# A change to a kernel

A Trainium2 kernel in raw Bass. Each change is traced through the code before it is run; then its result is given, and at the end why.

## The inputs

From the reference program:

~~~python
kernel_name = 'mk_macaron_d1_jaxref_r8_6294f9'
~~~

The reference program's inputs, by name, type and shape:

~~~text
L0_attn_u: float32 [2, 1024, 512]
L0_attn_Lambda_ri: float32 [64, 2]
L0_attn_p_ri: float32 [64, 2]
L0_attn_q_ri: float32 [64, 2]
L0_attn_Vc_ri: float32 [64, 64, 2]
L0_attn_Ct_ri: float32 [1, 64, 2]
L0_attn_Bp: float32 [64, 1]
L0_attn_D: float32 [1]
L0_attn_log_step: float32 [1]
L0_ffn_gate_q: int32 [1376, 512]
L0_ffn_gate_scale: float32 [1376]
L0_ffn_gate_A: float32 [512, 32]
L0_ffn_gate_B: float32 [32, 1376]
L0_ffn_up_q: int32 [1376, 512]
L0_ffn_up_scale: float32 [1376]
L0_ffn_up_A: float32 [512, 32]
L0_ffn_up_B: float32 [32, 1376]
L0_ffn_down_q: int32 [512, 1376]
L0_ffn_down_scale: float32 [512]
L0_ffn_down_A: float32 [1376, 32]
L0_ffn_down_B: float32 [32, 512]
~~~

## The kernel

This version passes the check below. Parts that the changes do not touch are left out, as marked.

~~~python
from contextlib import ExitStack
import concourse.bass as bass
from concourse import mybir
ALU = mybir.AluOpType
ACT = mybir.ActivationFunctionType
F32, F16, I32 = mybir.dt.float32, mybir.dt.float16, mybir.dt.int32
P = 128
Q_ZERO, Q_STEP, LR_SCALE, EPS = 7.5, 0.005, 0.02, 1e-5
Z_SCALE = 2.0 ** 11
A_SCALE = B_SCALE = 2.0 ** 8
P_SCALE = 2.0 ** 4
H_SCALE = 2.0 ** 2
LR_OUT = LR_SCALE / (P_SCALE * B_SCALE)
CHUNKS = [(0, 2), (2, 5), (5, 8), (8, 11)]
def s4_macaron(nc, x_d, state_d, step_d, gq_d, uq_d, dq_d, scales_d, ds_d, a_d, b_d, da_d, db_d,
               omega_d, opk_d, tab_d, out_d):
    T, H = x_d.shape
    I = gq_d.shape[1]
    R = b_d.shape[0] // 4
    NS = state_d.shape[0]
    KH = H // P
    M = -(-I // P)
    LAST = I - (M - 1) * P
    SUBS = T // P
    TILES = T // 512
    TS = 4
    L = H
    rows = [P] * (M - 1) + [LAST]
# ... lines 29 to 31 left out
    def uses(n, m):
        return n * (EVEN if m % 2 == 0 else ODD) + m // 2
    with ExitStack() as ctx:
        def sb(name, shape, dt=F32):
# ... lines 36 to 42 stand in the diff
        DQ = (M + 1) // 2
# ... lines 44 to 52 stand in the diff
        scales = sb("scales", [P, 2, M])
        d_scale = sb("d_scale", [P, H])
# ... lines 55 to 60 stand in the diff
        veps = sb("veps", [P, TS, 1])
        rstd = sb("rstd", [P, TS, 1])
        minus_half = sb("minus_half", [P, SUBS])
        c_stats = sb("c_stats", [P, 6])
        c_meanvar = sb("c_meanvar", [P, 2])
        c_nmean = sb("c_nmean", [P, SUBS])
        c_bias = sb("c_bias", [P, SUBS])
        c_veps = sb("c_veps", [P, SUBS])
        c_rstd = sb("c_rstd", [P, SUBS])
        zs = sb("zs", [P, 2, H])
        z16 = sb("z16", [P, TS, 2, H], F16)
        p_stack = sb("p_stack", [P, 2, 2, 4, R], F16)
        ident = sb("ident", [P, P])
        ident16 = sb("ident16", [P, P], F16)
        state = sb("state", [NS, 9 + 2 * NS])
        lam, pv, lv, bp, vct = (state[:, 0:2], state[:, 2:4],
                                state[:, 4:8].rearrange("n (i c) -> n i c", i=2),
                                state[:, 8:9], state[:, 9:9 + 2 * NS].rearrange("n (c m) -> n c m", c=2))
        step_in = sb("step_in", [P, 2])
        nlam = sb("nlam", [NS, 2])
        a_step = sb("a_step", [NS, 3])
        rr = sb("rr", [NS, 2, 2])
        omega_im = sb("omega_im", [NS, L])
        w1 = sb("w1", [NS, 8])
        w2 = sb("w2", [NS, 8])
        vt = sb("vt", [NS, 2, 2])
# ... lines 87 to 90 left out
        ones = sb("ones", [1, P])
        k_max = sb("k_max", [1, 1])
        k_scale = sb("k_scale", [P, 2])
# ... lines 94 to 114 left out
        silu, h32 = parts(work, [(P, 2, 512)] * 2)
        b_raw, a_raw = parts(work, [(P, 2, I), (P, KH, 2 * R)])
        da_raw, db_raw = parts(hT, [(P, M, R), (P, H)], start=raw_at)
        den, dsq, res = parts(dq_raw, [(NS, 2, L), (NS, 2, L), (NS, 2, L)])
        tab, omega_re = parts(gq_raw, [(P, 2, KH, L), (NS, 2, L)])
        phase, ptmp, toep, dtmp, dsum, czT_low = parts(
            uq_raw, [(P, 2, KH, P), (P, 2, P), (P, L), (P, 2, H), (P, H), (P, TS * H)])
        czs, = parts(uq_raw, [(P, 2, H)])
        cz16, toep16, czT_high = parts(gq_raw, [(P, TS * H), (P, L), (P, TS * H)])
        cz16 = cz16.bitcast(F16).rearrange("p (j a h) -> p j a h", j=TS, a=2)
        czT = [t.bitcast(F16).rearrange("p (j a k t) -> p j a k t", j=TS, a=2, k=KH)
               for t in (czT_low, czT_high)]
        toep16 = toep16.bitcast(F16).rearrange("p (a m) -> p a m", a=2)
# ... lines 128 to 136 left out
        s_kin = sem("s4_inputs_loaded")
# ... lines 138 to 144 left out
        s_dcast = sem("down_cast")
# ... lines 146 to 150 left out
        s_dhi = sem("low_rank_down_hi_ready")
        s_dw = sem("low_rank_down_ready")
        s_k = sem("dve_s4_step")
        s_kp = sem("pool_s4_step")
# ... lines 155 to 160 stand in the diff
        s_phase = sem("s4_phase_ready")
        s_toep = sem("s4_toeplitz_mm")
        s_tcopy = sem("s4_toeplitz_copied")
        s_masked = sem("s4_toeplitz_masked")
        s_max = sem("s4_toeplitz_max")
        s_maxmm = sem("s4_max_everywhere")
        s_split = sem("s4_toeplitz_split")
        class Ffn:
            def __init__(self):
                def s(what):
                    return sem(f"ffn_{what}")
                def two(what):
                    return [s(f"{what}_{b}") for b in range(2)]
                self.agg, self.var, self.rstd = s("ln_aggregated"), s("ln_var"), s("ln_rstd")
                self.zs, self.zhi, self.z16 = s("zs"), s("z_hi"), s("z16")
                self.tp0, self.xT0 = s("first_x_transposed"), s("first_xT_ready")
                self.xT = [s(f"xT_sub{j}_ready") for j in range(4)]
# ... lines 178 to 184 stand in the diff
                self.d_mm, self.d_read = two("d_mm"), two("d_read")
                self.dl_mm, self.dsum, self.x_out = s("dl_mm"), s("dsum"), s("x_updated")
        f = Ffn()
        c_agg, c_var, c_rs, c_nb = (sem("conv_aggregated"), sem("conv_var"), sem("conv_rstd"),
                                    sem("conv_bias"))
        c_zs, c_zhi = sem("conv_zs"), sem("conv_z_hi")
        c_z16, c_z16_rest = sem("conv_first_z16"), sem("conv_other_z16")
        c_zT = [sem(f"conv_zT_{j}_ready") for j in range(2 * TS)]
# ... lines 193 to 199 stand in the diff
        def after(eng, semaphore, count):
            if not isinstance(count, int) or count > 0:
                eng.wait_ge(semaphore, count)
        def p_bank(n, j):
            return bank[4 + j % 3] if isinstance(n, int) and n == 0 else bank[1]
# ... lines 205 to 209 left out
        block = ctx.enter_context(nc.Block())
# ... lines 211 to 213 left out
        def _(sp):
# ... lines 215 to 226 left out
            sp.dma_start(da_raw, da_d).then_inc(s_lrd, 16)
            sp.dma_start(db_raw, db_d).then_inc(s_lrd, 16)
            sp.dma_start(d_scale[:, :], ds_d.partition_broadcast(P)).then_inc(s_lrd, 16)
            sp.dma_start(dq_raw[:, :, :],
                         dq_d[0:DQ * P, :].rearrange("(m p) h -> p m h", p=P)).then_inc(s_dq[0], 16)
            sp.dma_start(state[:, :], state_d).then_inc(s_kin, 16)
            sp.dma_start(omega_im[:, :], omega_d[2, :].partition_broadcast(NS)).then_inc(s_kin, 16)
            sp.dma_start(opk[:, :, :], opk_d).then_inc(s_kin, 16)
            sp.dma_start(X[:, 2 * TS:SUBS, :], x_v[:, 2 * TS:SUBS, :]).then_inc(s_xrest[1], 16)
            sp.wait_ge(s_dcast, DQ)
            sp.dma_start(dq_raw[:, 0:M - 1 - DQ, :],
                         dq_d[DQ * P:(M - 1) * P, :].rearrange("(m p) h -> p m h", p=P)).then_inc(s_dq[1], 16)
            sp.dma_start(dq_raw[0:LAST, M - 1 - DQ, :], dq_d[(M - 1) * P:I, :]).then_inc(s_dq[1], 16)
            sp.wait_ge(s_gcast, len(CHUNKS))
            sp.dma_start(tab, tab_d.rearrange("c (k p) m -> p c k m", p=P)).then_inc(s_tab, 16)
            sp.dma_start(omega_re, omega_d[0:2, :].partition_broadcast(NS)).then_inc(s_tab, 16)
            def transpose(n, what, j):
                cols = slice(j * P, (j + 1) * P)
                if what == "x":
                    sp.wait_ge(f.z16, n * TS + j + 1)
                    sp.sem_inc(s_released, 1)
                    sp.dma_start(xT[:, :, :, cols].rearrange("p a k t -> p (a k) t"),
                                 z16[:, j, :, :].rearrange("p a h -> p (a h)"), transpose=True)\
                        .then_inc(f.xT[j], 16)
                else:
                    sp.wait_ge(f.p_stack, n * TS + j + 1)
                    sp.wait_ge(f.ul_mm, n * M)
                    sp.sem_inc(s_released, 1)
                    sp.dma_start(PT[:, :, cols], p_stack[:, j % 2, :, :, :].rearrange("p g a r -> p (g a r)"),
                                 transpose=True).then_inc(f.PT[j % 2], 16)
# ... lines 257 to 280 left out
            with sp.Fori(0, SUBS) as s:
                sp.wait_ge(f.x_out, s + (SUBS + 1))
                sp.dma_start(out_v[:, bass.ds(s, 1), :], X[:, bass.ds(s, 1), :]).then_inc(s_out, 16)
            sp.wait_ge(s_out, 16 * SUBS)
        @block.gpsimd
        def _(pool):
            pool.memset(minus_half[:, :], -0.5).then_inc(s_const, 1)
            pool.memset(ones[:, :], 1.0).then_inc(s_const, 1)
            pool.memset(ident[:, :], 0.0).then_inc(s_const, 1)
            pool.memset(ident16[:, :], 0.0).then_inc(s_const, 1)
# ... lines 291 to 308 left out
            def link(ins):
                steps[0] += 1
                ins.then_inc(s_kp, 1)
                pool.wait_ge(s_kp, steps[0])
            def s4_norms_real():
                pool.wait_ge(s_kin, 48)
# ... lines 315 to 317 left out
                link(pool.tensor_scalar(a_step[:, 1:2], a_step[:, 0:1], 2.0, None, ALU.mult))
                link(pool.tensor_tensor(a_step[:, 2:3], nlam[:, 0:1], a_step[:, 1:2], ALU.subtract))
                pool.tensor_scalar(den[:, 0, :], omega_re[:, 0, :], a_step[:, 1:2], None, ALU.mult)
                pool.tensor_scalar(dsq[:, 0, :], omega_re[:, 1, :], nlam[:, 0:1], None, ALU.mult)
                link(pool.tensor_scalar(dsq[:, 1, :], omega_im[:, :], lam[:, 1:2], None, ALU.mult))
                link(pool.tensor_tensor(den[:, 0, :], den[:, 0, :], dsq[:, 0, :], ALU.add))
                link(pool.tensor_tensor(den[:, 0, :], den[:, 0, :], dsq[:, 1, :], ALU.add))
            def s4_norms_imag():
                pool.tensor_scalar(den[:, 1, :], omega_im[:, :], a_step[:, 2:3], None, ALU.mult)
                link(pool.tensor_scalar(dsq[:, 1, :], omega_re[:, 1, :], nlam[:, 1:2], None, ALU.mult))
                link(pool.tensor_tensor(den[:, 1, :], den[:, 1, :], dsq[:, 1, :], ALU.add))
                pool.tensor_tensor(dsq[:, 0, :], den[:, 0, :], den[:, 0, :], ALU.mult)
                link(pool.tensor_tensor(dsq[:, 1, :], den[:, 1, :], den[:, 1, :], ALU.mult))
# ... lines 331 to 335 left out
            pool.tensor_scalar(ub_w[:, :], b_raw[:, 1, :], B_SCALE, 0.0, ALU.mult, ALU.add).then_inc(s_bhi[1], 1)
            for c in range(1, len(CHUNKS)):
                cast_gate(c)
            for m in range(M):
                if m == DQ:
# ... lines 341 to 347 stand in the diff
            tile_rstds(1, range(3, TS))
            s4_norms_imag()
            with pool.Fori(2, TILES) as n:
# ... lines 351 to 358 left out
            def conv_low(i):
                b, j = i % 2, i % TS
                pool.wait_ge(c_zhi, i + 1)
                pool.tensor_tensor(cz16[:, j, 1, :], czs[:, b, :], cz16[:, j, 0, :], ALU.subtract)\
                    .then_inc(c_z16_rest, 1)
            conv_rstds(0, slice(0, SUBS - TS))
            pool.wait_ge(s_tcopy, 1)
            pool.affine_select(out=toep[:, 0:P], in_=toep[:, 0:P], compare_op=ALU.is_ge, fill=0.0, base=0,
                               pattern=[[1, P]], channel_multiplier=-1).then_inc(s_masked, 1)
            for i in range(TS, SUBS):
                conv_low(i)
                if i == 2 * TS - 1:
                    conv_rstds(1, slice(SUBS - TS, SUBS))
                if i - TS - 1 in LN_STEP:
                    q = LN_STEP[i - TS - 1]
                    ln_rstd(SUBS + q, q)
            with pool.Fori(TILES + 1, 2 * TILES) as n:
                tile_rstds(n)
        @block.scalar
        def _(act):
# ... lines 379 to 382 left out
            nc.scalar.activation(a_step[:, 0:1], step_in[0:NS, 0:1], ACT.Exp, scale=-1.0).then_inc(s_exp, 1)
            def p_high(n, j):
                act.wait_ge(f.p_mm, n * TS + j + 1)
                if isinstance(n, int) and n * TS + j < TS + 2:
                    after(act, f.p_t0, n * TS + j - 1)
                else:
                    act.wait_ge(f.PT[j % 2], (n - 1) * 32 + j // 2 * 16)
                for slot, part in ((0, 0), (3, 0), (2, 1)):
                    last = nc.scalar.activation(
                        p_stack[:, j % 2, :, slot, :],
                        p_bank(n, j)[:, part * 2 * R:(part + 1) * 2 * R].rearrange("p (g r) -> p g r", g=2),
                        ACT.Copy, scale=P_SCALE / (Z_SCALE * A_SCALE))
                last.then_inc(f.p_hi, 1)
            def p_out(j):
                act.wait_ge(f.p_t0, j + 1)
# ... lines 398 to 408 stand in the diff
                                     bank[bank_t][:, :].bitcast(F16).rearrange("p (a k t) -> p a k t", a=2, k=KH),
                                     ACT.Copy).then_inc(f.xT0, 1)
            def scaled(acc, g, m):
                return nc.scalar.activation(acc, acc, ACT.Copy, scale=scales[0:rows[m], g, m:m + 1])
            def h_high(n, m):
                b, r = m % 2, rows[m]
                act.wait_ge(f.h[b], uses(n, m) + 1)
                nc.scalar.activation(hT[0:r, m, 0, :], h32[0:r, b, :], ACT.Copy, scale=H_SCALE * LR_OUT)\
                    .then_inc(f.hhi[b], 1)
            def gate_silu(n, m):
                b, r = m % 2, rows[m]
                act.wait_ge(f.gl_mm, n * M + m + 1)
                after(act, f.h[b], uses(n, m))
                nc.scalar.activation(silu[0:r, b, :], gate_bank[b][0:r, :], ACT.Silu, scale=LR_OUT)\
                    .then_inc(f.silu[b], 1)
            def tile(n, more, s4=False):
                for m in range(M):
                    b, r = m % 2, rows[m]
# ... lines 427 to 432 left out
                    if m:
                        h_high(n, m - 1)
                    if isinstance(n, int) and n == 0 and m in (0, 2, 4):
# ... lines 436 to 449 stand in the diff
                act.wait_ge(c_nb, 1 + i // (SUBS - TS))
                if i >= 2:
                    wait_z16(act, i - 2)
                nc.scalar.activation(czs[:, b, :], X[:, i, :], ACT.Identity, bias=c_bias[:, i:i + 1],
                                     scale=c_rstd[:, i:i + 1]).then_inc(c_zs, 1)
                act.wait_ge(c_zs, i + 1)
                if i >= TS:
                    before = i - TS
                    act.wait_ge(c_zT[before % (2 * TS)], before // (2 * TS) * 16 + 16)
                nc.scalar.activation(cz16[:, j, 0, :], czs[:, b, :], ACT.Copy).then_inc(c_zhi, 1)
            def cast_up(c):
                act.wait_ge(s_q[c], 32)
                cols = slice(CHUNKS[c][0] * P, min(CHUNKS[c][1] * P, I))
                nc.scalar.activation(uw[:, :, cols], uq_raw[:, :, cols], ACT.Copy, bias=-Q_ZERO)\
# ... lines 464 to 468 left out
            nc.scalar.activation(gb_w[:, :], b_raw[:, 0, :], ACT.Copy, scale=B_SCALE).then_inc(s_bhi[0], 1)
# ... lines 470 to 491 left out
            with act.Fori(TILES + 1, 2 * TILES - 1) as n:
                tile(n, True)
            tile(2 * TILES - 1, False)
        @block.vector
        def _(dve):
# ... lines 497 to 504 left out
            def ln_apply(n, j, s):
                b, k = j % 2, n * TS + j
                after(dve, f.z16, k - 1)
                dve.wait_ge(f.rstd, k + 1)
                V.tensor_scalar(zs[:, b, :], at(s), meanvar[:, j, 0:1], rstd[:, j, :],
                                ALU.subtract, ALU.mult).then_inc(f.zs, 1)
                dve.wait_ge(f.zs, k + 1)
                if isinstance(n, int) and n == 1:
                    dve.wait_ge(f.tp0, j + 1)
                else:
                    after(dve, f.xT[j], (n - 1) * 16)
                V.tensor_copy(z16[:, j, 0, :], zs[:, b, :]).then_inc(f.zhi, 1)
                dve.wait_ge(f.zhi, k + 1)
                V.tensor_tensor(z16[:, j, 1, :], zs[:, b, :], z16[:, j, 0, :], ALU.subtract)\
                    .then_inc(f.z16, 1)
            def p_split(n, j):
                dve.wait_ge(f.p_hi, n * TS + j + 1)
                V.scalar_tensor_tensor(p_stack[:, j % 2, :, 1, :],
# ... lines 523 to 532 stand in the diff
                V.scalar_tensor_tensor(hT[0:r, m, 1, :], h32[0:r, b, :], H_SCALE * LR_OUT, hT[0:r, m, 0, :],
                                       ALU.mult, ALU.subtract).then_inc(f.hlo[b], 1)
            def down_read(n, j):
# ... lines 536 to 542 stand in the diff
                s = k - base * TS
# ... lines 544 to 550 stand in the diff
                if base == 0:
                    dve.drain()
                    V.bn_stats(c_stats[:, :], at(s))
                    dve.drain()
                    V.bn_aggr(c_meanvar[:, :], c_stats[:, :]).then_inc(c_agg, 1)
                    dve.wait_ge(c_agg, s + 1)
                    V.tensor_scalar(c_nmean[:, bass.ds(s, 1)], c_meanvar[:, 0:1], -1.0, None, ALU.mult)
                    V.tensor_scalar(c_veps[:, bass.ds(s, 1)], c_meanvar[:, 1:2], EPS, 1.0 / Z_SCALE ** 2,
                                    ALU.add, ALU.mult).then_inc(c_var, 1)
            def tile(n, base, more, s4=False):
                k0 = (n + 1) * TS
                x0 = k0 - base * TS
                for m in range(M):
                    b, r, k = m % 2, rows[m], uses(n, m)
                    dve.wait_ge(f.ul_mm, n * M + m + 1)
                    dve.wait_ge(f.silu[b], k + 1)
                    after(dve, f.hlo[b], k)
                    V.tensor_tensor(h32[0:r, b, :], silu[0:r, b, :], up_bank[b][0:r, :], ALU.mult)\
# ... lines 569 to 571 left out
                    if isinstance(n, int) and n == 0 and m == 1:
                        dve.wait_ge(s_xrest[0], 16)
                    if isinstance(n, int) and n == 0 and m == 2:
                        down_b()
                    if isinstance(n, int) and n == 0 and m == 4:
                        down_a()
                    if more and m in (1, 3, 6, 8):
                        j = (1, 3, 6, 8).index(m)
                        ln_stats(k0 + j, j, x0 + j)
                    if more and m in (5, 7):
                        j = (5, 7).index(m)
                        ln_apply(n + 1, j, x0 + j)
                    if s4:
# ... lines 585 to 591 left out
                            s4_roots()
                        if m in (6, 8):
                            s4_phase(m - 6, m - 4)
                h_low(n, M - 1)
# ... lines 596 to 626 stand in the diff
                dve.wait_ge(s_ahi, 1)
                V.scalar_tensor_tensor(a_w[:, :, 2 * R:4 * R], a_raw, A_SCALE, a_w[:, :, 0:2 * R],
                                       ALU.mult, ALU.subtract).then_inc(s_aw, 1)
            def low_rank_b(g):
                w, last = (gb_w, ub_w)[g], slice(3 * R, 4 * R)
                dve.wait_ge(s_bhi[g], 1)
                V.scalar_tensor_tensor(w[last, :], b_raw[last, g, :], B_SCALE, w[last, :],
                                       ALU.mult, ALU.subtract).then_inc(s_bw, 1)
            def down_b():
                dve.wait_ge(s_lrd, 48)
                last = slice(3 * R, 4 * R)
                V.tensor_scalar(d_scale[:, :], d_scale[:, :], 0.5 * Q_STEP / H_SCALE, None, ALU.mult)
                V.tensor_scalar(db_w[:, :], db_raw, B_SCALE, None, ALU.mult).then_inc(s_dhi, 1)
                dve.wait_ge(s_dhi, 1)
# ... lines 641 to 651 stand in the diff
                steps[0] += 1
                ins.then_inc(s_k, 1)
                dve.wait_ge(s_k, steps[0])
# ... lines 655 to 661 stand in the diff
                    V.tensor_scalar(vt[:, 0, :], rr[:, 1, :], li, None, ALU.mult)
                    link(V.tensor_scalar(vt[:, 1, :], rr[:, 0, :], li, None, ALU.mult))
                    V.scalar_tensor_tensor(w1[:, 2 * i:2 * i + 2], rr[:, 0, :], lr, vt[:, 0, :],
                                           ALU.mult, ALU.add)
                    link(V.scalar_tensor_tensor(w1[:, 4 + 2 * i:6 + 2 * i], rr[:, 1, :], lr, vt[:, 1, :],
                                                ALU.mult, ALU.subtract))
                V.tensor_scalar(w2[:, 0:4], w1[:, 4:8], -1.0, None, ALU.mult)
                V.tensor_copy(w2[:, 4:8], w1[:, 0:4])
            def s4_inverse(half):
                dve.wait_ge(s_den, 1)
                cols = slice(half * L // 2, (half + 1) * L // 2)
# ... lines 673 to 678 left out
            def product(o, ar, ai, br, bi):
# ... lines 680 to 682 left out
                link(V.tensor_tensor(cw[:, 15, :], ai, br, ALU.mult))
                V.tensor_tensor(cw[:, o, :], cw[:, 12, :], cw[:, 13, :], ALU.subtract)
                link(V.tensor_tensor(cw[:, o + 1, :], cw[:, 14, :], cw[:, 15, :], ALU.add))
            def s4_sums():
                dve.wait_ge(s_cauchy, 1)
                link(V.tensor_copy(cs[:, :, :], bank[5][:, 0:8 * KH].rearrange("p (k c) -> p k c", c=8)))
# ... lines 689 to 691 left out
                link(V.tensor_scalar(cw[:, 4, :], cw[:, 4, :], 1.0, None, ALU.add))
            def s4_roots():
                V.tensor_tensor(cw[:, 6, :], cw[:, 4, :], cw[:, 4, :], ALU.mult)
                link(V.tensor_tensor(cw[:, 7, :], cw[:, 5, :], cw[:, 5, :], ALU.mult))
                link(V.tensor_tensor(cw[:, 6, :], cw[:, 6, :], cw[:, 7, :], ALU.add))
                link(V.reciprocal(cw[:, 7, :], cw[:, 6, :]))
                V.tensor_tensor(cw[:, 8, :], cw[:, 4, :], cw[:, 7, :], ALU.mult)
                link(V.scalar_tensor_tensor(cw[:, 9, :], cw[:, 5, :], -1.0, cw[:, 7, :],
                                            ALU.mult, ALU.mult))
                product(10, cw[:, 2, :], cw[:, 3, :], cw[:, 8, :], cw[:, 9, :])
                V.tensor_tensor(cw[:, 0, :], cs[:, :, 0], cw[:, 10, :], ALU.subtract)
                link(V.tensor_tensor(cw[:, 1, :], cs[:, :, 4], cw[:, 11, :], ALU.subtract))
                link(V.tensor_scalar(cw[:, 2:4, :], cw[:, 0:2, :], 2.0 / (L * Z_SCALE), None, ALU.mult))
            def s4_phase(k0, k1):
                dve.wait_ge(s_tab, 32)
                for k in range(k0, k1):
                    at_r, at_i = cw[:, 2, k:k + 1], cw[:, 3, k:k + 1]
                    cos, sin = tab[:, 0, k, 0:P], tab[:, 1, k, 0:P]
                    V.tensor_scalar(ptmp[:, 0, :], sin, at_i, None, ALU.mult)
                    link(V.tensor_scalar(ptmp[:, 1, :], cos, at_i, None, ALU.mult))
                    V.scalar_tensor_tensor(phase[:, 0, k, :], cos, at_r, ptmp[:, 0, :], ALU.mult, ALU.add)
                    link(V.scalar_tensor_tensor(phase[:, 1, k, :], sin, at_r, ptmp[:, 1, :],
                                                ALU.mult, ALU.subtract))
# ... lines 715 to 717 left out
            def s4_diagonal():
# ... lines 719 to 721 left out
                V.scalar_tensor_tensor(toep[:, 0:P], ident[:, :], d_col[:, :], toep[:, 0:P],
                                       ALU.mult, ALU.add).then_inc(s_masked, 1)
            def s4_maximum():
                dve.wait_ge(s_masked, 2)
                V.tensor_reduce(k_max[:, :], toep[0:1, :], mybir.AxisListType.X, ALU.max,
# ... lines 727 to 733 stand in the diff
                V.tensor_tensor(toep16[:, 1, :], toep[:, :], toep16[:, 0, :], ALU.subtract).then_inc(s_split, 1)
            def conv_low(i):
                b, j = i % 2, i % TS
                dve.wait_ge(c_zhi, i + 1)
                V.tensor_tensor(cz16[:, j, 1, :], czs[:, b, :], cz16[:, j, 0, :], ALU.subtract)\
                    .then_inc(c_z16, 1)
            def conv_add(i):
                j = i % TS
                dve.wait_ge(c_mm[j], i // TS + 1)
                V.scalar_tensor_tensor(X[:, i, :], c_bank[j][:, :], k_scale[:, 0:1], X[:, i, :],
                                       ALU.mult, ALU.add).then_inc(c_out[j], 1)
# ... lines 745 to 751 left out
            p_split(0, 0)
            low_rank_b(0)
            p_split(0, 1)
# ... lines 755 to 757 left out
            p_split(0, 2)
            p_split(0, 3)
# ... lines 760 to 762 left out
            with dve.Fori(1, TILES - 1) as n:
                tile(n, 0, True)
            tile(TILES - 1, 0, False, s4=True)
            for i in range(SUBS):
                if i in LN_STEP:
                    q = LN_STEP[i]
                    dve.wait_ge(c_out[q], 1)
# ... lines 770 to 775 left out
            for j in range(TS):
                dve.wait_ge(c_out[j], SUBS // TS)
            tile(TILES, TILES, True)
            with dve.Fori(TILES + 1, 2 * TILES - 1) as n:
                tile(n, TILES, True)
            tile(2 * TILES - 1, TILES, False)
        @block.tensor
        def _(pe):
            mm = nc.tensor.matmul
            def x_transpose(j, k, bank_t):
                pe.wait_ge(f.z16, k + 1)
                after(pe, f.xT0, k - 1)
                dst = bank[bank_t][:, :].bitcast(F16).rearrange("p (a k t) -> p a k t", a=2, k=KH)
                for a in range(2):
                    for c in range(KH):
                        last = nc.tensor.transpose(dst[:, a, c, :], z16[:, j, a, c * P:(c + 1) * P],
                                                   ident16[:, :])
                last.then_inc(f.tp0, 1)
            def p_product(n, j):
                if isinstance(n, int) and n == 0:
                    pe.wait_ge(f.xT0, j + 1)
                else:
                    pe.wait_ge(f.xT[j], n * 16)
                if not (isinstance(n, int) and n == 0 and j < 3):
                    pe.wait_ge(f.p_stack, j - 2 if isinstance(n, int) and n == 0 else n * TS + j)
                for c in range(KH):
                    for a in range(2):
                        last = mm(p_bank(n, j)[:, 0:4 * R], xT[:, a, c, j * P:(j + 1) * P], a_w[:, c, :],
                                  start=(c == 0 and a == 0), stop=(c == KH - 1 and a == 1))
                last.then_inc(f.p_mm, 1)
            def p_transpose(j):
                pe.wait_ge(f.p_stack, j + 1)
                after(pe, f.PT0, j)
                for g in range(2):
# ... lines 810 to 847 stand in the diff
                    w, dst, done = ((gw, gate_bank[b], f.g_mm), (uw, up_bank[b], f.u_mm))[g]
# ... lines 849 to 857 stand in the diff
                        for a in range(2):
                            last = mm(dst[0:r, :], w[:, c, cols], xT[:, a, c, :],
                                      start=(c == 0 and a == 0), stop=(c == KH - 1 and a == 1))
                    last.then_inc(done, 1)
                def low_rank(g, m):
                    b, r, cols = m % 2, rows[m], slice(m * P, m * P + rows[m])
                    w, dst, done = ((gb_w, gate_bank[b], f.gl_mm), (ub_w, up_bank[b], f.ul_mm))[g]
                    pe.wait_ge((f.tg, f.tu)[g][b], uses(n, m) + 1)
                    if m == 0 and g == 0:
                        if isinstance(n, int) and n == 0:
                            pe.wait_ge(f.PT0, TS)
                        else:
                            for b_pt in range(2):
                                pe.wait_ge(f.PT[b_pt], n * 32)
                    if isinstance(n, int) and n == 0 and m == 0:
                        pe.wait_ge(s_bw, g + 1)
                    mm(dst[0:r, :], w[:, cols], PT[:, g, :], start=False, stop=True,
                       skip_group_check=True).then_inc(done, 1)
                started = first and n == 0
                for m in range(M):
                    for g in range(2):
                        if not (started and m == 0):
                            product(g, m)
                        if m:
                            low_rank(g, m - 1)
                    if s4 and m == 2:
# ... lines 884 to 922 stand in the diff
                    last = mm(bank[5][:, cols], res[:, 1, k * P:(k + 1) * P], w2[:, :], start=False, stop=True)
                last.then_inc(s_cauchy, 1)
            def toeplitz(n):
# ... lines 926 to 943 stand in the diff
                        last = mm(c_bank[j][:, c * P:L], czT[i // TS % 2][:, j, a, c, :],
                                  toep16[:, t, 0:L - c * P],
                                  start=(c == 0 and a == 0 and t == 0), stop=(c == KH - 1 and t == 1))
                last.then_inc(c_mm[j], 1)
            pe.wait_ge(s_ident, 2)
            def first_products(j):
                pe.wait_ge(f.xT0, j + 1)
                cols = slice(j * P, (j + 1) * P)
                for g, w in enumerate((gw, uw)):
                    pe.wait_ge((s_gcast, s_ucast)[g], 1)
                    for c in range(KH):
                        for a in range(2):
                            last = mm(bank[g][:, cols], w[:, c, 0:P], xT[:, a, c, cols],
                                      start=(j == 0 and c == 0 and a == 0), stop=(c == KH - 1 and a == 1),
                                      skip_group_check=True)
                    if j == TS - 1:
                        last.then_inc((f.g_mm, f.u_mm)[g], 1)
# ... lines 961 to 967 left out
            p_product(0, 0)
            p_product(0, 1)
            p_transpose(0)
            first_products(2)
            p_product(0, 2)
            p_transpose(1)
            p_product(0, 3)
# ... lines 975 to 991 left out
def kernel(**inputs):
# ... lines 993 to 997 left out
    H = a["L0_attn_u"].shape[-1]
    I = a["L0_ffn_gate_q"].shape[0]
    M = -(-I // P)
# ... lines 1001 to 1015 left out
    tab = _np.stack([_np.cos(angle), _np.sin(angle)]).astype(_np.float32)
# ... lines 1017 to 1040 left out
~~~

## The check

Each version is built for the chip and then run in the instruction-level simulator with its race detector on. The run must end, and the outputs must be finite and agree with the reference within bounds. A version can fail by a data race, a semaphore race, a deadlock, NaN or inf, wrong values, a read of memory that it has not written, or a refusal by the build. The simulator fills memory that was never written with NaN and refuses most reads of bytes that still belong to an earlier tile.

## Change 1, to the kernel above

~~~diff
--- before.py
+++ after.py
@@ -36,7 +36,9 @@
             return ctx.enter_context(nc.sbuf_tensor(name, shape, dt))
         def sem(name):
             return ctx.enter_context(nc.semaphore(name))
-        bank = [ctx.enter_context(nc.psum_tensor(f"bank{i}", [P, 512], F32)) for i in range(8)]
+        bank = [ctx.enter_context(nc.psum_tensor(f"bank{i}", [P, 512], F32)) for i in range(4)]
+        down_acc = [ctx.enter_context(nc.psum_tensor(f"down_acc{b}", [P, 2, 512], F32)) for b in range(2)]
+        bank += [down_acc[b][:, h, :] for b in range(2) for h in range(2)]
         X = sb("X", [P, SUBS, H])
         gq_raw = sb("gq_raw", [P, KH, I], I32)
         uq_raw = sb("uq_raw", [P, KH, I], I32)
@@ -44,9 +46,10 @@
         dq_raw = sb("dq_raw", [P, DQ, H], I32)
         gw = sb("gw", [P, KH, I], F16)
         uw = sb("uw", [P, KH, I], F16)
-        dw = sb("dw", [P, M, H], F16)
+        HH = H // 2
+        HALF = HH + 2 * R
+        dw = sb("dw", [P, M, 2, HALF], F16)
         a_w = sb("a_w", [P, KH, 4 * R], F16)
-        da_w = sb("da_w", [P, M, 4, R], F16)
         gb_w = sb("gb_w", [P, I], F16)
         ub_w = sb("ub_w", [P, I], F16)
         db_w = sb("db_w", [P, H], F16)
@@ -55,6 +58,7 @@
         xT = sb("xT", [P, 2, KH, 512], F16)
         PT = sb("PT", [P, 2, 512], F16)
         PdT = sb("PdT", [P, 512], F16)
+        pd_stack = sb("pd_stack", [P, 2, 4, R], F16)
         hT = sb("hT", [P, M, 2, 512], F16)
         stats = sb("stats", [P, 6])
         meanvar = sb("meanvar", [P, TS, 2])
@@ -155,6 +159,7 @@
         s_den = sem("s4_norms_ready")
         s_inverse = sem("s4_inverses_ready")
         s_bmm = sem("s4_b_mm")
+        s_bread = sem("s4_b_copied")
         s_exp = sem("s4_step_exp")
         s_res = sem("s4_resolvents_ready")
         s_cauchy = sem("s4_cauchy_mm")
@@ -178,7 +183,8 @@
                 self.p_mm, self.p_hi, self.p_stack = s("p_mm"), s("p_hi"), s("p_stack")
                 self.p_t0, self.PT0 = s("first_p_transposed"), s("first_PT_ready")
                 self.PT = two("PT_ready")
-                self.pd_mm, self.pd_hi, self.pd_out = s("pd_mm"), s("pd_hi"), s("pd_ready")
+                self.pd_mm, self.pd_hi, self.pd_stack = s("pd_mm"), s("pd_hi"), s("pd_stack")
+                self.pd_t, self.pd_out = s("pd_transposed"), s("PdT_ready")
                 self.g_mm, self.gl_mm, self.u_mm, self.ul_mm = s("g_mm"), s("gl_mm"), s("u_mm"), s("ul_mm")
                 self.tg, self.tu = two("gate_scaled"), two("up_scaled")
                 self.silu, self.h, self.hhi, self.hlo = two("silu"), two("h"), two("hhi"), two("hlo")
@@ -193,7 +199,7 @@
         c_mm = [sem(f"conv_mm_{j}") for j in range(TS)]
         c_out = [sem(f"conv_out_{j}") for j in range(TS)]
         gate_bank, up_bank = (bank[0], bank[2]), (bank[1], bank[3])
-        c_bank = [bank[4], bank[5], bank[2], bank[3]]
+        c_bank = bank[4:8]
         AHEAD = TS + 2
         LN_STEP = {TS - 1 + 2 * q: q for q in range(TS)}
         P_STEP = {2 * TS + 2 * q: q for q in range(TS)}
@@ -341,7 +347,8 @@
                     tile_rstds(1, range(0, 2))
                 if m in (0, DQ):
                     pool.wait_ge(s_dq[m // DQ], 16 if m == 0 else 32)
-                pool.tensor_scalar(dw[0:rows[m], m, :], dq_raw[0:rows[m], m % DQ, :], -Q_ZERO, 1.0,
+                pool.tensor_scalar(dw[0:rows[m], m, :, 0:HH],
+                                   dq_raw[0:rows[m], m % DQ, :].rearrange("p (c h) -> p c h", c=2), -Q_ZERO, 1.0,
                                    ALU.add, ALU.mult).then_inc(s_dcast, 1)
             tile_rstds(1, range(2, 3))
             s4_norms_real()
@@ -398,11 +405,19 @@
                 nc.scalar.activation(PT[:, :, j * P:(j + 1) * P],
                                      bank[7][:, 0:P].bitcast(F16).rearrange("p (a t) -> p a t", a=2),
                                      ACT.Copy).then_inc(f.PT0, 1)
-            def pd_high(n):
-                act.wait_ge(f.pd_mm, n + 1)
-                after(act, f.dl_mm, n * TS)
-                nc.scalar.activation(PdT[:, :], bank[2][:, :], ACT.Copy,
-                                     scale=1.0 / (H_SCALE * A_SCALE)).then_inc(f.pd_hi, 1)
+            def pd_high(n, j):
+                k = n * TS + j
+                act.wait_ge(f.pd_mm, k + 1)
+                after(act, f.pd_t, k - 1)
+                for slot, col in ((0, 0), (3, 0), (2, R)):
+                    last = nc.scalar.activation(pd_stack[:, j % 2, slot, :], down_acc[j % 2][:, 0, HH + col:HH + col + R],
+                                                ACT.Copy, scale=1.0 / (H_SCALE * A_SCALE))
+                last.then_inc(f.pd_hi, 1)
+            def pd_copy(n, j):
+                act.wait_ge(f.pd_t, n * TS + j + 1)
+                after(act, f.dl_mm, n * TS + j)
+                nc.scalar.activation(PdT[:, j * P:(j + 1) * P], bank[3][:, 0:P // 2].bitcast(F16), ACT.Copy)\
+                    .then_inc(f.pd_out, 1)
             def x_out(j, k, bank_t):
                 act.wait_ge(f.tp0, k + 1)
                 nc.scalar.activation(xT[:, :, :, j * P:(j + 1) * P],
@@ -436,14 +451,19 @@
                         cast_up(1 + m // 2)
                 gate_silu(n, M - 1)
                 h_high(n, M - 1)
-                pd_high(n)
-                if more:
-                    for j in range(TS):
+                for j in range(TS):
+                    pd_high(n, j)
+                    pd_copy(n, j)
+                    if more:
                         p_high(n + 1, j)
+                    if s4 and j == 1:
+                        act.wait_ge(s_toep, 1)
+                        nc.scalar.activation(toep[:, :], bank[0][:, :], ACT.Copy).then_inc(s_tcopy, 1)
+                    if s4 and j == 2:
+                        for i in range(2):
+                            conv_norm(i)
                 if s4:
-                    act.wait_ge(s_toep, 1)
-                    nc.scalar.activation(toep[:, :], bank[2][:, :], ACT.Copy).then_inc(s_tcopy, 1)
-                    for i in range(AHEAD):
+                    for i in range(2, AHEAD):
                         conv_norm(i)
             def conv_norm(i):
                 b, j = i % 2, i % TS
@@ -523,10 +543,11 @@
                                        p_bank(n, j)[:, 0:2 * R].rearrange("p (g r) -> p g r", g=2),
                                        P_SCALE / (Z_SCALE * A_SCALE), p_stack[:, j % 2, :, 0, :],
                                        ALU.mult, ALU.subtract).then_inc(f.p_stack, 1)
-            def pd_split(n):
-                dve.wait_ge(f.pd_hi, n + 1)
-                V.scalar_tensor_tensor(PdT[R:2 * R, :], bank[2][R:2 * R, :], 1.0 / (H_SCALE * A_SCALE),
-                                       PdT[R:2 * R, :], ALU.mult, ALU.subtract).then_inc(f.pd_out, 1)
+            def pd_split(n, j):
+                dve.wait_ge(f.pd_hi, n * TS + j + 1)
+                V.scalar_tensor_tensor(pd_stack[:, j % 2, 1, :], down_acc[j % 2][:, 0, HH:HH + R],
+                                       1.0 / (H_SCALE * A_SCALE), pd_stack[:, j % 2, 0, :],
+                                       ALU.mult, ALU.subtract).then_inc(f.pd_stack, 1)
             def h_low(n, m):
                 b, r = m % 2, rows[m]
                 dve.wait_ge(f.hhi[b], uses(n, m) + 1)
@@ -536,7 +557,8 @@
                 b, k = j % 2, n * TS + j
                 dve.wait_ge(f.d_mm[b], n * 2 + j // 2 + 1)
                 after(dve, f.dsum, k - 1)
-                V.tensor_tensor(dtmp[:, b, :], bank[4 + b][:, :], d_scale[:, :], ALU.mult)\
+                V.tensor_tensor(dtmp[:, b, :].rearrange("p (c h) -> p c h", c=2), down_acc[b][:, :, 0:HH],
+                                d_scale[:, :].rearrange("p (c h) -> p c h", c=2), ALU.mult)\
                     .then_inc(f.d_read[b], 1)
             def down_add(n, j, base):
                 b, k = j % 2, n * TS + j
@@ -544,7 +566,7 @@
                 dve.wait_ge(f.dl_mm, k + 1)
                 after(dve, f.x_out, k)
                 dve.wait_ge(f.d_read[b], n * 2 + j // 2 + 1)
-                V.scalar_tensor_tensor(dsum[:, :], bank[6][:, :], 0.5 * LR_SCALE / B_SCALE,
+                V.scalar_tensor_tensor(dsum[:, :], bank[2][:, :], 0.5 * LR_SCALE / B_SCALE,
                                        dtmp[:, b, :], ALU.mult, ALU.add).then_inc(f.dsum, 1)
                 dve.wait_ge(f.dsum, k + 1)
                 V.tensor_tensor(at(s), at(s), dsum[:, :], ALU.add).then_inc(f.x_out, 1)
@@ -596,31 +618,31 @@
                 if more:
                     for j in (2, 3):
                         ln_apply(n + 1, j, x0 + j)
-                pd_split(n)
-                if more:
-                    p_split(n + 1, 0)
-                    p_split(n + 1, 1)
-                down_read(n, 0)
-                if more:
-                    p_split(n + 1, 2)
-                down_add(n, 0, base)
-                if more:
-                    p_split(n + 1, 3)
-                down_read(n, 1)
-                down_add(n, 1, base)
+                for j in (0, 1):
+                    pd_split(n, j)
+                    if more:
+                        p_split(n + 1, j)
+                    down_read(n, j)
+                    down_add(n, j, base)
                 if s4:
                     s4_diagonal()
                     s4_maximum()
-                    for i in range(TS):
-                        conv_low(i)
-                        if i == 1:
-                            s4_split()
                 if isinstance(n, int) and n == 0:
                     s4_vectors()
                     s4_inverse(0)
                 for j in (2, 3):
+                    pd_split(n, j)
+                    if more:
+                        p_split(n + 1, j)
                     down_read(n, j)
                     down_add(n, j, base)
+                    if s4 and j == 2:
+                        s4_split()
+                        conv_low(0)
+                        conv_low(1)
+                if s4:
+                    conv_low(2)
+                    conv_low(3)
             def low_rank_a():
                 dve.wait_ge(s_lr, 16)
                 V.tensor_scalar(a_w[:, :, 0:2 * R], a_raw, A_SCALE, None, ALU.mult).then_inc(s_ahi, 1)
@@ -641,11 +663,9 @@
                 V.scalar_tensor_tensor(db_w[last, :], db_raw[last, :], B_SCALE, db_w[last, :],
                                        ALU.mult, ALU.subtract)
             def down_a():
-                for slot in (0, 1, 3):
-                    hi = V.tensor_scalar(da_w[:, :, slot, :], da_raw, A_SCALE, None, ALU.mult)
-                hi.then_inc(s_dhi, 1)
+                V.tensor_scalar(dw[:, :, 0, HH:HH + R], da_raw, A_SCALE, None, ALU.mult).then_inc(s_dhi, 1)
                 dve.wait_ge(s_dhi, 2)
-                V.scalar_tensor_tensor(da_w[:, :, 2, :], da_raw, A_SCALE, da_w[:, :, 0, :],
+                V.scalar_tensor_tensor(dw[:, :, 0, HH + R:HALF], da_raw, A_SCALE, dw[:, :, 0, HH:HH + R],
                                        ALU.mult, ALU.subtract).then_inc(s_dw, 1)
             steps = [0]
             def link(ins):
@@ -655,7 +675,7 @@
             def s4_vectors():
                 dve.wait_ge(s_kin, 48)
                 dve.wait_ge(s_bmm, 1)
-                V.tensor_copy(rr[:, :, 0], bank[7][0:NS, 0:2])
+                V.tensor_copy(rr[:, :, 0], bank[0][0:NS, 0:2]).then_inc(s_bread, 1)
                 link(V.tensor_copy(rr[:, :, 1], pv))
                 for i in range(2):
                     lr, li = lv[:, i, 0:1], lv[:, i, 1:2]
@@ -727,7 +747,7 @@
                                 apply_absolute_value=True).then_inc(s_max, 1)
             def s4_split():
                 dve.wait_ge(s_maxmm, 1)
-                link(V.tensor_scalar(k_scale[:, 0:1], bank[3][:, 0:1], 1e-30, 2.0 ** -13, ALU.max, ALU.mult))
+                link(V.tensor_scalar(k_scale[:, 0:1], bank[1][:, 0:1], 1e-30, 2.0 ** -13, ALU.max, ALU.mult))
                 link(V.reciprocal(k_scale[:, 1:2], k_scale[:, 0:1]))
                 link(V.tensor_scalar(toep[:, :], toep[:, :], k_scale[:, 1:2], None, ALU.mult))
                 link(V.tensor_copy(toep16[:, 0, :], toep[:, :]))
@@ -810,38 +830,37 @@
                     last = nc.tensor.transpose(bank[7][:, g * P // 2:(g + 1) * P // 2].bitcast(F16),
                                                p_stack[:, j % 2, g, :, :].rearrange("p a r -> p (a r)"), ident16[:, :])
                 last.then_inc(f.p_t0, 1)
-            def pd_product(n, half):
-                if half == 0:
-                    pe.wait_ge(f.silu[M % 2], uses(n, M - 2) + 1)
-                    pe.wait_ge(f.hlo[0], uses(n, M - 3) + 1)
-                    pe.wait_ge(f.hlo[1], uses(n, M - 4) + 1)
-                for m in (range(0, DQ), range(DQ, M))[half]:
-                    if m >= M - 2:
-                        pe.wait_ge(f.hlo[m % 2], uses(n, m) + 1)
+            def h_ready(n, m):
+                if m in (0, 1):
+                    pe.wait_ge(f.hlo[m], uses(n, M - 3 - m) + 1)
+                if m >= M - 2:
+                    pe.wait_ge(f.hlo[m % 2], uses(n, m) + 1)
+            def down_pass(n, j, c, blocks):
+                b, width = j % 2, (HALF, HH)[c]
+                if c == 0 and blocks[0] == 0:
+                    after(pe, f.d_read[b], n * 2 + j // 2)
+                for m in blocks:
+                    if j == 0 and c == 0:
+                        h_ready(n, m)
+                        if isinstance(n, int) and n == 0:
+                            pe.wait_ge(s_dcast, m + 1)
                     for a in range(2):
-                        last = mm(bank[2][:, :], da_w[0:rows[m], m, :, :].rearrange("p a r -> p (a r)"),
-                                  hT[0:rows[m], m, a, :], start=(m == 0 and a == 0),
+                        last = mm(down_acc[b][:, c, 0:width], hT[0:rows[m], m, a, j * P:(j + 1) * P],
+                                  dw[0:rows[m], m, c, 0:width], start=(m == 0 and a == 0),
                                   stop=(m == M - 1 and a == 1))
-                if half:
-                    last.then_inc(f.pd_mm, 1)
+                if blocks[-1] == M - 1:
+                    last.then_inc((f.pd_mm, f.d_mm[b])[c], 1)
+            def pd_transpose(n, j):
+                pe.wait_ge(f.pd_stack, n * TS + j + 1)
+                after(pe, f.pd_out, n * TS + j)
+                nc.tensor.transpose(bank[3][:, 0:P // 2].bitcast(F16),
+                                    pd_stack[:, j % 2, :, :].rearrange("p a r -> p (a r)"), ident16[:, :])\
+                    .then_inc(f.pd_t, 1)
             def down_low(n, j):
-                pe.wait_ge(f.pd_out, n + 1)
+                pe.wait_ge(f.pd_out, n * TS + j + 1)
                 after(pe, f.dsum, n * TS + j)
-                mm(bank[6][:, :], PdT[:, j * P:(j + 1) * P], db_w[:, :], start=True, stop=True)\
+                mm(bank[2][:, :], PdT[:, j * P:(j + 1) * P], db_w[:, :], start=True, stop=True)\
                     .then_inc(f.dl_mm, 1)
-            def down_half(n, j, half):
-                b = j % 2
-                if half == 0:
-                    after(pe, f.d_read[b], n * 2 + j // 2)
-                for m in (range(0, DQ), range(DQ, M))[half]:
-                    if j == 0 and isinstance(n, int) and n == 0:
-                        pe.wait_ge(s_dcast, m + 1)
-                    for a in range(2):
-                        last = mm(bank[4 + b][:, :], hT[0:rows[m], m, a, j * P:(j + 1) * P],
-                                  dw[0:rows[m], m, :], start=(m == 0 and a == 0),
-                                  stop=(m == M - 1 and a == 1))
-                if half:
-                    last.then_inc(f.d_mm[b], 1)
             def tile(n, more, s4=False, first=False):
                 def product(g, m):
                     b, r, cols = m % 2, rows[m], slice(m * P, m * P + rows[m])
@@ -849,9 +868,10 @@
                     after(pe, (f.silu, f.h)[g][b], uses(n, m))
                     if m == 0 and g == 1:
                         pe.wait_ge(f.p_stack, n * TS + TS)
-                    if first and m == 1 and g == 0 and n != 0:
-                        for out_read in c_out:
-                            pe.wait_ge(out_read, SUBS // TS)
+                    if m == 0 and g == 0 and not (isinstance(n, int) and n == 0):
+                        pe.wait_ge(s_bread, 1)
+                    if m == 1 and g == 0:
+                        after(pe, f.dsum, n * TS)
                     if isinstance(n, int) and n == 0:
                         pe.wait_ge((s_gcast, s_ucast)[g], 1 + sum(m >= m1 for _, m1 in CHUNKS))
                     for c in range(KH):
@@ -884,39 +904,35 @@
                         cauchy(n)
                 if isinstance(n, int) and n == 0:
                     pe.wait_ge(s_dw, 1)
-                    pe.wait_ge(s_kin, 48)
-                    for c in range(2):
-                        last = mm(bank[7][0:NS, c:c + 1], vct[:, c, :], bp, start=True, stop=True)
-                    last.then_inc(s_bmm, 1)
-                pd_product(n, 0)
-                for g in range(2):
-                    low_rank(g, M - 1)
-                down_half(n, 0, 0)
-                pd_product(n, 1)
-                if more:
-                    p_product(n + 1, 0)
-                if more:
-                    p_product(n + 1, 1)
-                down_half(n, 0, 1)
-                down_low(n, 0)
-                down_half(n, 1, 0)
-                if more:
-                    p_product(n + 1, 2)
-                if s4:
-                    toeplitz(n)
-                down_half(n, 1, 1)
-                down_low(n, 1)
-                if more:
-                    p_product(n + 1, 3)
-                for j in (2, 3):
-                    down_half(n, j, 0)
-                    down_half(n, j, 1)
-                    down_low(n, j)
+                if first and n != 0:
+                    for out_read in c_out:
+                        pe.wait_ge(out_read, SUBS // TS)
+                EARLY = range(0, M - 2)
+                LATE = range(M - 2, M)
+                for j in range(TS):
+                    down_pass(n, j, 0, EARLY)
+                    if j == 0:
+                        for g in range(2):
+                            low_rank(g, M - 1)
+                    down_pass(n, j, 0, LATE)
+                    if more:
+                        p_product(n + 1, j)
+                    if j == 0 and isinstance(n, int) and n == 0:
+                        pe.wait_ge(s_kin, 48)
+                        for c in range(2):
+                            last = mm(bank[0][0:NS, c:c + 1], vct[:, c, :], bp, start=True, stop=True)
+                        last.then_inc(s_bmm, 1)
+                    if s4 and j == 1:
+                        toeplitz(n)
+                    down_pass(n, j, 1, EARLY)
                     if s4 and j == 2:
                         toeplitz_max()
+                    pd_transpose(n, j)
+                    down_pass(n, j, 1, LATE)
+                    down_low(n, j)
             def cauchy(n):
                 pe.wait_ge(s_res, 1)
-                pe.wait_ge(f.d_read[1], n * 2)
+                pe.wait_ge(f.d_read[0], n * 2)
                 for k in range(KH):
                     cols = slice(8 * k, 8 * k + 8)
                     mm(bank[5][:, cols], res[:, 0, k * P:(k + 1) * P], w1[:, :], start=True, stop=False)
@@ -926,18 +942,18 @@
                 pe.wait_ge(s_phase, 1)
                 for k in range(KH):
                     for c in range(2):
-                        last = mm(bank[2][:, :], phase[:, c, k, :], tab[:, c, k, :],
+                        last = mm(bank[0][:, :], phase[:, c, k, :], tab[:, c, k, :],
                                   start=(k == 0 and c == 0), stop=(k == KH - 1 and c == 1))
                 last.then_inc(s_toep, 1)
             def toeplitz_max():
                 pe.wait_ge(s_const, 4)
                 pe.wait_ge(s_max, 1)
-                mm(bank[3][:, 0:1], ones[:, :], k_max[:, :], start=True, stop=True).then_inc(s_maxmm, 1)
+                mm(bank[1][:, 0:1], ones[:, :], k_max[:, :], start=True, stop=True).then_inc(s_maxmm, 1)
             def conv_product(i):
                 j = i % TS
                 pe.wait_ge(c_zT[i % (2 * TS)], i // (2 * TS) * 16 + 16)
-                if i < 2:
-                    pe.wait_ge(f.d_read[i], 2 * TILES)
+                if i < TS:
+                    pe.wait_ge(f.d_read[i // 2], 2 * TILES)
                 after(pe, c_out[j], i // TS)
                 for c in range(KH):
                     for a, t in (0, 0), (1, 0), (0, 1):
~~~

### Trace

1. Hunks in order.
 - Banks 4–7 become `down_acc[b][:, h, :]`, two two-bank tensors.
 - `dw` becomes [P, M, 2, HALF], `da_w` goes, `pd_stack` is new.
 - `s_bread`, `pd_stack` and `pd_t` semaphores are new.
 - `c_bank` moves from 4, 5, 2, 3 to 4..7.
 - Pool's down cast writes `dw[..., 0:HH]`.
 - ACT: `pd_high(n, j)`, `pd_copy`, a new tail order, Toeplitz copy from bank 0.
 - DVE: `pd_split(n, j)`, two-bank `down_read`, `down_add` from bank 2, a new tail order, `down_a` into `dw`, `s4_vectors` from bank 0, `k_scale` from bank 1.
 - PE: `down_pass`, `pd_transpose`, `down_low` to bank 2, new product waits, s_bmm and Toeplitz in bank 0, maximum in bank 1, conv waits.

2. Sizes. CHUNKS gives M = 11, so DQ = 6. Banks are 512 wide, so H = 512, HH = 256 and KH = 4. Four stacked slots fill 128 rows, so R = 32 and HALF = 320. `dw` is 11·2·320·2 = 14080 bytes; the old `dw` plus `da_w` was 11264 + 2816 = 14080. Growth is 512 bytes for `pd_stack`. PSUM is 4 + 2·2 = 8 banks. Output widths 320 and 256 each start at a bank base and stay inside one 2 KiB bank, as the Trainium skill's PSUM page demands of a matmul.

3. Who writes `dw`? Pool fills 0:HH of both halves per m, with `s_dcast` waited as m + 1 in j = 0, c = 0. DVE fills 256:288 and 288:320 of half 0 in `down_a`; PE waits `s_dw` before the first pass. The Pool and DVE bytes are disjoint. Half 1 is read only to width HH, so its unwritten tail is never touched. Closed.

4. Values. `pd_stack` slots 0 and 3 take the hi product, slot 2 the `HH + R` column (low part of da), slot 1 the fp32 value minus slot 0. The old `da_w` order was hi, hi, lo, hi with a residual in rows R:2R; `db_w` keeps its residual in the last group. After the transpose, rows of `PdT` match. Scale 1/(H_SCALE·A_SCALE) is unchanged.

5. `h_ready` for M = 11: m = 0 waits `hlo[0]` for block 8, m = 1 waits `hlo[1]` for block 7; EARLY is 0..8, so evens to 8 and odds to 7 are covered. LATE waits blocks 9 and 10. Does EARLY hang before `low_rank(g, 10)`? Block 8 needs only low rank through 9, already issued in the loop. LATE needs block 10, whose low-rank matmuls precede it. No cycle.

6. Are banks 0–3 free in the tail? `hlo` of 9 and 10 means h has been computed, so gate and up reads of all four banks are over. `p_product(n+1, 0)` in bank 1, s_bmm in bank 0, `down_low` in bank 2 and `pd_transpose` in bank 3 all follow LATE of j = 0 on PE, whose matmuls the skill's TensorE page says run in program order. The next tile's bank 2 write waits `f.dsum` at n·TS; bank 3 is covered because `down_low` waited `pd_out` for j = 3; bank 0 waits `s_bread`; bank 1 waits `p_stack` n·TS + TS.

7. In tile 0, `started` skips `product(·, 0)` and with it the `p_stack` wait. Do the first passes overwrite banks 4–7 while P values remain? `low_rank(0, 0)` waits `PT0` ≥ 4; each `PT0` follows a transpose that waited `p_stack` j + 1. So all four splits and bank 7's reads are finished. The question is answered by that chain.

8. Reuse of `down_acc`. j = 0 waits `d_read[0]` ≥ 2n, j = 2 waits 2n + 1. `down_read` comes after `pd_split` on DVE, which waits ACT's `pd_hi`; so no reader remains. While ACT and DVE read bank 4, PE writes bank 5, then 6: distinct banks. ACT and DVE reads of bank 4 are ordered by `pd_hi`. `d_mm` increments on the c = 1 stop, before the two-bank read.

9. `pd_stack` and `PdT`: `pd_high` at k waits `pd_t` ≥ k − 1, i.e. transposes through k − 2, the same slot's last reader. `pd_copy` waits `dl_mm` ≥ k, covering the previous tile's read of those columns. `pd_transpose` waits `pd_out` ≥ k before rewriting bank 3.

10. Steady-tile cycle check. ACT runs high0, copy0, p_high0; DVE split0, p_split0, read0, add0; PE c0 pass, p_product0, c1 EARLY, transpose0, LATE, low0. copy0 needs transpose0, which needs split0. p_split0 needs p_high0. `p_product(n+1, 1)` needs p_split0, which depends on nothing later on PE. add0 needs low0, which needs copy0. j = 3 repeats this with counts 4n + 4; it drains.

11. Tile 0 extras. s_bmm is issued at j = 0; `s4_vectors` reads bank 0 after add1 and raises `s_bread`, before tile 1's product. `s4_inverse` waits `s_den` from Pool, whose printed inputs do not need the later `p_split(1, 2)`. No loop there.

12. Cauchy in bank 5 waits `d_read[0]` ≥ 2n, the right owner now. The read in `s4_sums` is linked and feeds `s4_roots` and `s4_phase`, ahead of `h_low(n, 10)` on DVE; the c = 1 pass into bank 5 follows PE's wait on that `hlo`.

13. S4 tile tail. PE runs Toeplitz at j = 1 into bank 0; ACT copies it after `s_toep`; Pool masks; DVE does diagonal and maximum before `pd_split(2)`; PE's `toeplitz_max` at j = 2 waits `s_max`. `s4_split` follows add2, which needs copy2, before ACT's conv_norm(0, 1). conv_low(0, 1) waits those norms; `pd_split(3)` follows, and ACT's j = 3 comes after its norms. conv_norm(2) then needs conv_low(0), already past. No cycle.

14. Aliases: `czs` lies on `phase`, and `cz16` and `toep16` on `tab`. Their new early writes follow ACT's `s_toep` wait, or for DVE `s_masked`/`s_maxmm`, so PE's last reads are done.

15. Convolution: banks 4, 5 wait `d_read[0]` and 6, 7 wait `d_read[1]`, each 2·TILES; `i // 2` picks correctly for i = 0..3. Banks 2 and 3 no longer hold convolution results, so moving the `c_out` waits to just before the first pass of tile TILES suffices. The call giving `first` is left out.

16. Forecast: no fault was found. The riskiest new access is the c = 0 accumulation into bank 4 or 6 while ACT and DVE evacuate the rank columns; `after(pe, f.d_read[b], n * 2 + j // 2)` closes it. The version should pass; the left-out lines are the remaining doubt.

Verdict before the run: it passes the check (chance of passing: 85 in 100).

### Result

The version passed the check.

## Why change 1 passed

A near version failed with a data race:

~~~text
PsumBankConflict: PSUM bank conflict (core 0): Activation READ(bank0) and the earlier PE WRITE(bank0) both use PSUM bank 0, partitions 0-31, and nothing orders them: the earlier instruction is PE instruction #318 and engine Activation is only synchronized with PE instructions through #306.
Prior Instruction I-3680 :  PE Matmult out=[dt.float32@bank0_set+1:[[512, 64], [1, 1]]] in=[dt.float32@state_set+8:[[137, 64], [1, 1]], dt.float32@state_set+73:[[137, 64], [1, 64]]] start_tensor_calc=True stop_tensor_calc=True tile_size=(64, 64) tile_position=(0, 0)  update:S[s4_b_mm]++1
[cut]
~~~

From that version to this one (the hunks that bear on the fault; 3 others are left out):

~~~diff
--- before.py
+++ after.py
@@ -899,8 +905,4 @@
                 if isinstance(n, int) and n == 0:
                     pe.wait_ge(s_dw, 1)
-                    pe.wait_ge(s_kin, 48)
-                    for c in range(2):
-                        last = mm(bank[0][0:NS, c:c + 1], vct[:, c, :], bp, start=True, stop=True)
-                    last.then_inc(s_bmm, 1)
                 if first and n != 0:
                     for out_read in c_out:
@@ -916,12 +918,17 @@
                     if more:
                         p_product(n + 1, j)
+                    if j == 0 and isinstance(n, int) and n == 0:
+                        pe.wait_ge(s_kin, 48)
+                        for c in range(2):
+                            last = mm(bank[0][0:NS, c:c + 1], vct[:, c, :], bp, start=True, stop=True)
+                        last.then_inc(s_bmm, 1)
                     if s4 and j == 1:
                         toeplitz(n)
                     down_pass(n, j, 1, EARLY)
+                    if s4 and j == 2:
+                        toeplitz_max()
                     pd_transpose(n, j)
                     down_pass(n, j, 1, LATE)
                     down_low(n, j)
-                    if s4 and j == 2:
-                        toeplitz_max()
             def cauchy(n):
                 pe.wait_ge(s_res, 1)
~~~

The place most easily broken is bank 0. The change moves the s4 B product from `bank[7]` to `bank[0]`, which is also the gate accumulator that ACT reads in `gate_silu` for even blocks, block 10 included. In the near version the two one-column matmuls were issued right after `pe.wait_ge(s_dw, 1)`, before the first down pass. The message names the pair: the PE Matmult updating `s4_b_mm`, then an Activation READ of bank 0 with nothing ordering them. The reader is likely the in-place scaling of block 10's gate product (`scaled`, whose call is in left-out lines), not its SiLU: the SiLU waits on `f.gl_mm` for a low-rank matmul that PE issues after #318, while counting the printed matmuls back from #318 puts #306 at the last matmul of `product(0, 10)`. The message as printed names the reader's engine and bank, not its instruction.

In this version the same matmuls stand after `down_pass(n, j, 0, LATE)` at j = 0. That pass runs `h_ready` for m = 9 and 10, waiting on `f.hlo`. The `hlo` of block 10 follows its h, and h follows `f.silu`, so ACT's reads of banks 0 and 2 and DVE's reads of banks 1 and 3 are complete before PE writes there. `s_bread` then holds tile 1's gate product until DVE has copied the result.

The rule is in the message, and the Trainium skill's PSUM page agrees: two engines on one bank and quadrant must be ordered, whatever the addresses. The `toeplitz_max` move shows no separate failure; it was not run alone.

On a chip. No chip run of this version is shown, and a pass in the simulator leaves that open.

The trace in hindsight. The forecast was right. Step 6 decided it: "s_bmm in bank 0 ... follow LATE of j = 0", with the `hlo` wait behind it; that is exactly what the near version lacked. Step 11 leaves the Pool work behind `s_den` partly in left-out lines, and step 15 says so of the call giving `first`; step 3's writers of `dw` rest on printed lines, and step 14's aliases on printed `parts` calls whose definition is in left-out lines. The pass settles these doubts for the simulator only. The recount agrees: 11·2·320·2 = 14080 bytes, and 4 + 2·2 = 8 banks.

To carry over. When a small product moves into another PSUM bank, find the last reader of that bank on every other engine and check that the issuing engine has waited on something after that read; disjoint columns do not help.
